# Two gated graph layers, normalisation and a power-of-two weighted neighbour sum

A Trainium2 kernel in raw Bass, and a series of changes to it. Each change is traced through the code, then its result is given.

The kernel streams a 4096 by 4096 adjacency matrix through seven `stream` slots, two 128-row tiles per load, and the tensor engine multiplies them with node states into PSUM accumulators. For each of eight node chunks per layer, `combine` adds the two accumulator halves into `mx`, `gates` writes four gate terms into the banks `rz_ps` and `n_ps`, and the scalar and vector engines form the new state. In the first pass the vector engine also marks the edges, and `chain` turns them into codes that `expand` makes into bf16 weights. During and after the second layer, `share` multiplies these weights with the split supports into the eight banks of `end_ps`, which are the same banks that the earlier stages used. Each engine runs its own program in one block, and counted semaphores such as `pair_used`, `gates_done`, `rz_made`, `h_made` and `block_done` order them.

## The inputs

The reference program's inputs, by name, type and shape:

~~~text
x: float32 [4096, 64]
adj: float32 [4096, 4096]
L0_gnn_W1: float32 [64, 64]
L0_gnn_wih1: float32 [192, 64]
L0_gnn_whh1: float32 [192, 64]
L0_gnn_bih1: float32 [192]
L0_gnn_bhh1: float32 [192]
L0_gnn_W2: float32 [64, 64]
L0_gnn_wih2: float32 [192, 64]
L0_gnn_whh2: float32 [192, 64]
L0_gnn_bih2: float32 [192]
L0_gnn_bhh2: float32 [192]
L1_gnn_weight: float32 [64, 64]
L1_gnn_bias: float32 [64]
~~~

## The kernel

This version passes the check below. Parts that the changes do not touch are left out, as marked.

~~~python
from contextlib import ExitStack
import concourse.bass as bass
from concourse import mybir
F32 = mybir.dt.float32
BF16 = mybir.dt.bfloat16
F16 = mybir.dt.float16
U8 = mybir.dt.uint8
U16 = mybir.dt.uint16
I32 = mybir.dt.int32
U32 = mybir.dt.uint32
ALU = mybir.AluOpType
ACT = mybir.ActivationFunctionType
AX_X = mybir.AxisListType.X
P = 128
N = 4096
D = 64
CW = 512
NCH = N // CW
KT = CW // P
NT = N // P
NP = NT // 2
PW = 2 * CW
SLOTS = 7
NEIGH = 100
GUARD = NT // 2
EDGE_BIT = 7
CODE_ZERO = (1 << EDGE_BIT) + GUARD
CODE_SHIFT = 27
EXP_ONE = 1 << 23
EPS = 1e-5
ROOT = 0.125
SET_POOL = 14
HW = CW // 2
BLK = KT * CW
TRI = (0, 0, 2, 3, 4, 4, 4, 5)
KEPT = range(2, 6)
BY_TURNS = [0, 8, 1, 9, 2, 10, 3, 11, 4, 12, 5, 13, 6, 14, 7, 15]
PAIRS = [list(range(NP)), list(range(NP)),
         [0, 4, 1, 5, 8, 9, 10, 11, 6, 12, 7, 13, 2, 14, 3, 15],
         [0, 8, 1, 9, 2, 10, 3, 11, 6, 12, 7, 13, 4, 14, 5, 15],
         BY_TURNS, BY_TURNS, BY_TURNS,
         [0, 10, 1, 11, 2, 12, 3, 13, 4, 14, 5, 6, 7, 15, 8, 9]]
QUADS = [(slice(0, 2), slice(2, 4), slice(4, 6), slice(6, 8))] * 2 + \
    [(slice(0, 4, 2), slice(4, 6), slice(1, 4, 2), slice(6, 8))] + \
    [(slice(0, 2), slice(4, 6), slice(2, 4), slice(6, 8))] * 4 + \
    [(slice(0, 2), slice(5, 7), slice(2, 4), slice(4, 8, 3))]
NEED = [(8, 12, 16)] * 2 + [(8, 15, 16)] * 5 + [(8, 13, 16)]
TURN = [(0, 10), (0, 11), (0, 12), (0, 13), (1, 8), (1, 9), (1, 10), (1, 11), (1, 12),
        (0, 14), (0, 15)]
LOADS = [(b, q) for b in range(NCH) for q in PAIRS[b]] + [(NCH + s, q) for s, q in TURN] + [(NCH + 1, q) for q in (13, 14, 15)] + \
        [(NCH + s, q) for s in range(2, NCH) for q in range(2 * TRI[NCH - 1 - s], NP)]
LOAD_AT = {pair: n for n, pair in enumerate(LOADS)}
USED = [1 + max(n for n, (g, q) in enumerate(LOADS) if g == step) for step in range(2 * NCH)]
COMBINE = (0, 0, 0, 0, 0, 0, 0, 0)
GATES, SIG, TT, TANH, NEWH, RELU, NODE, TO_MID = 2, 2, 4, 5, 5, 6, 8, 9
FOLD, TO_BF, COUNT, START = 1, 3, 5, 6
KEEP, KEEP_ADD = 9, 10
EARLY = NCH - 2
CHAIN_EARLY = {6: {12: 1, 14: 1}, 7: {9: 1, 12: 1}}
N_EARLY = sum(sum(n.values()) for n in CHAIN_EARLY.values())
ALONG_PAIRS = {1: 12, 2: 12, 3: 12, 4: 12, 5: 12, 6: 13}
FIRST = [NCH * NP, *(NCH * NP + len(TURN) + sum(ALONG_PAIRS[u] for u in range(1, t))
                     for t in range(1, NCH))]
STATE_AT = [FIRST[1] - 1, *(n + SLOTS for n in FIRST[1:NCH - 1]), len(LOADS)]
RES_AT = [FIRST[1], *(n + SLOTS + 3 for n in FIRST[1:NCH - 1]), len(LOADS)]
ALONG = 4
ORDER = [(t - 2, i) for t in range(2, 7) for i in range(ALONG)] + \
    [(0, 4), (1, 4), (2, 4), (3, 4), (4, 4), (5, 0), (5, 1), (5, 2), (5, 3),
     (0, 5), (1, 5), (2, 5), (3, 5), (6, 0), (6, 1), (6, 2), (6, 3), (5, 4), (6, 4), (4, 5),
     (7, 0), (7, 1), (7, 2), (7, 3), (7, 4), (5, 5), (6, 5), (7, 5)] + \
    [(j, 6) for j in range(NCH)] + [(j, 7) for j in range(NCH)]
GATES_END, NODES_END = [(0, 4), (0, 5)], [(3, 4), (3, 5)]
AT = {block: n for n, block in enumerate(ORDER)}
RING = 5 * ALONG
NODE_AT = {1: 5, 2: 3, 3: 3, 4: 3, 5: 3, 6: 3}
SHARE_AT = {2: (0, 1, 4, 6), 3: (0, 1, 4, 6), 4: (0, 1, 4, 6), 5: (0, 1, 4, 6), 6: (0, 1, 4, 6)}
AHEAD = [(0, 4), (1, 4), (0, 5), (2, 4), (1, 5), (3, 4), (2, 5), (4, 4), (3, 5)]
REST = [block for block in ORDER[RING:] if block not in AHEAD]
PLACES = ["w0", "w1"] + [f"s{i}" for i in range(SLOTS)] + ["m"] + [f"d{i}" for i in range(1, 10)]
AGAIN = ["w0", "w1", "m"] + [f"d{i}" for i in range(1, 10)]
PLACE = {block: ("w0", "w1", "x" if n < 3 * ALONG else "k")[n % 3]
         for n, block in enumerate(ORDER[:RING])}
PLACE.update({block: f"d{n}" for n, block in zip((1, 3, 2, 5, 4, 7, 6, 9, 8), AHEAD)})
PLACE.update({block: (PLACES + AGAIN + AGAIN)[n] for n, block in enumerate(REST)})
BY_DVE = [REST[n] for n in (4, 6, 8, 10, 12, 14, 15, 17, 18, 20, 22, 24, 26, 28, 30, 32, 34)]
BY_ACT = [(0, 0), (0, 1), (0, 2), (0, 3), (1, 0), (1, 1), (1, 2), AHEAD[0]] + \
# ... lines 87 to 90 left out
ACT_EXPANDS = {1: (0, 0, 3), 2: (1, 1, 3), 3: (1, 1, 4), 4: (1, 1, 4), 5: (1, 1, 4),
               6: (1, 1, 3), 7: (1, 1, 2), 8: (1, 1, 3)}
DVE_EXPANDS = {1: (0, 0, 0), 2: (0, 0, 0), 3: (0, 0, 0), 4: (0, 0, 0), 5: (0, 0, 0), 6: (0, 0, 0),
               7: (0, 0, 3), 8: (2, 1, 4)}
ACT_END = (1, 1, 1, 1, 1, 1, 1, 0)
DVE_END = (1, 1, 1, 1, 1, 1, 1, 0)
def place_free(block):
    place = PLACE[block]
    before = [n for n in range(AT[block]) if PLACE[ORDER[n]] == place]
    if place[0] == "d":
        before.append(AT[int(place[1:]) // 2, 1 if int(place[1:]) % 2 else 3])
    return max(before) + 1 if before else 0
PLACE_USED = {f"s{i}": 1 + max(n for n in range(len(LOADS)) if n % SLOTS == i)
# ... lines 104 to 106 left out
AT_BI, AT_BH, AT_BNI, AT_BNH = AT_WT + D, AT_WT + D + 4, AT_WT + D + 8, AT_WT + D + 10
CONSTS = AT_BNH + 2
OUT_ACT = (0, 2, 4)
def tile_step(j, k):
    return 4 * j + 3 - k + (j > 3)
def chain_tiles(first, last):
    return [(n // KT, KT - 1 - n % KT) for n in range(first, last)]
def codes_count(j, k, late=True):
    n = KT * j + KT - 1 - k
    return n + 1 + (N_EARLY if late else 0)
CHAIN = [chain_tiles(*x) for x in ((0, 4), (4, 8), (8, 12), (12, 16), (16, 20), (20, 25), (25, 30),
                                   (30, 32), (32, 32))]
def build(nc, adj_t, x_t, x_pairs, w1, consts, bias, out):
    with ExitStack() as ctx:
        def sb(name, shape, dt):
            return ctx.enter_context(nc.sbuf_tensor(name, shape, dt))
        def sem(name):
            return ctx.enter_context(nc.semaphore(name))
# ... lines 125 to 168 left out
        ident2 = sb("ident2", [P, D], F32)
        to_x1s = sb("to_x1s", [P, 2 * P], F32)
        centre = sb("centre", [P, D], F32)
        tri = sb("tri", [P, P], BF16)
        code_bias = sb("code_bias", [P, 1], F32)
        start_bias = sb("start_bias", [P, 1], F32)
        m_acc = [ctx.enter_context(nc.psum_tensor(f"m_acc{i}", [P, CW], F32)) for i in range(2)]
        rz_ps, n_ps = [ctx.enter_context(nc.psum_tensor(name, [P, CW], F32))
                       for name in ("rz_ps", "n_ps")]
        r_ps, z_ps, nh_ps, ni_ps = rz_ps[:, 0:HW], n_ps[:, 0:HW], rz_ps[:, HW:CW], n_ps[:, HW:CW]
        node_ps = rz_ps
        out_ps = [ctx.enter_context(nc.psum_tensor(f"out{i}", [P, CW], F32)) for i in range(4)]
        count_ps, spare_ps = out_ps[0:2], out_ps[3]
        end_ps = out_ps + [m_acc[0], m_acc[1], n_ps, rz_ps]
        def m2_bank(b):
            return out_ps[2 + b % 2]
        def acc_bank(g):
            return m2_bank(2 * NCH - 1 - g) if g in (NCH, NCH + 1) else m_acc[g % 2]
        def kept_part(b):
            half = slice((b % 2) * D, (b % 2 + 1) * D)
            other = slice((1 - b % 2) * D, (2 - b % 2) * D)
            return half, other, (b - KEPT[0]) // 2
        def state_of(g):
            return hx[:, bass.ts(g if g < NCH else 2 * NCH - 1 - g, HW)]
        def block(j, i):
            at = ((NCH - 1 - j) * NCH + NCH - 1 - i) * BLK
            return codes[:, at:at + BLK]
        def dead(n):
            at = ((NCH - 1 - n // 2) * NCH + ALONG + 2 * (n % 2)) * BLK
            return codes[:, at:at + 2 * BLK]
        def weights(j, i):
            place = PLACE[j, i]
            n = int(place[1:] or 0)
            if place[0] == "w":
                return wexp[:, n, :]
            if place[0] == "s":
                return stream[:, n, :].bitcast(BF16)
            if place[0] == "d":
                return dead(n).bitcast(BF16)
            if place == "x":
                return s_in[:, NT * D // 2:].bitcast(BF16)
            if place == "k":
                return kept[:, :, :].rearrange("p a i -> p (a i)").bitcast(BF16)
            return s_mid[:, N // 4:N // 2].bitcast(BF16)
        def support(j):
            if j < 2:
                return sup_0[:, j]
            if j < 6:
                at = dead(0).bitcast(F16)[:, (j - 2) * CW:(j - 1) * CW]
            else:
                at = s_mid[:, 0:CW].bitcast(F16)[:, (j - 6) * CW:(j - 5) * CW]
            return at.rearrange("p (k h d) -> p k h d", h=2, d=D)
        def edges(c, b, first, n):
            at = (c * NCH + b) * BLK + first * CW
            return codes[:, at:at + n * CW]
        def quads(b, which):
            return codes[:, :].bitcast(U16).rearrange(
                "p (c b e) -> p c b e", c=NCH, b=NCH)[:, which, b, :]
        def tile_edges(c, k, dt):
            at = c * NCH * BLK
            return codes[:, at:at + NCH * BLK].bitcast(dt).rearrange(
                "p (b k i) -> p b k i", b=NCH, k=KT)[:, :, k, :]
        def running(n, dt):
            return run[n % 2][:, :].bitcast(dt).rearrange("p (b i) -> p b i", b=NCH)
        def halves(ps):
            return ps[:, :].rearrange("p (k h d) -> p k h d", h=2, d=D)
        def x1b_nodes(i):
            return x1b[:, i * KT * D:(i + 1) * KT * D].rearrange("p (k d) -> p k d", d=D)
        x_in = [sem(f"x_in{i}") for i in range(NCH)]
        w1_in, consts_loaded = sem("w1_in"), sem("consts_loaded")
        adj_in = [sem(f"adj_in{i}") for i in range(SLOTS)]
        pair_used, mask_made, sum_made = sem("pair_used"), sem("mask_made"), sem("sum_made")
        s_bf_made, count_done, start_made = sem("s_bf_made"), sem("count_done"), sem("start_made")
        guarded, run_made, codes_made = sem("guarded"), sem("run_made"), sem("codes_made")
        xw_done, xw_copied = sem("xw_done"), sem("xw_copied")
        high_copied, m_ready = sem("high_copied"), sem("m_ready")
        m2_copied, m2_kept = sem("m2_copied"), sem("m2_kept")
        state_in, gates_done = sem("state_in"), sem("gates_done")
        rz_made = sem("rz_made")
        t_made, n_made, d_made, h_made = sem("t_made"), sem("n_made"), sem("d_made"), sem("h_made")
        node_done, s_mid_made = sem("node_done"), sem("s_mid_made")
        x_c_in, sq_made, sums_of_sq = sem("x_c_in"), sem("sq_made"), sem("sums_of_sq")
        var_made, rstd_made, x1_made = sem("var_made"), sem("rstd_made"), sem("x1_made")
        bias_centred, x1b_made = sem("bias_centred"), sem("x1b_made")
        sup_high, sup_made = sem("sup_high"), sem("sup_made")
        by_act, by_dve, block_done = sem("by_act"), sem("by_dve"), sem("block_done")
        half_made, y_made = sem("half_made"), sem("y_made")
        o_by_act, o_by_dve = sem("o_by_act"), sem("o_by_dve")
        out_stored = sem("out_stored")
        set_pool, set_dve, scale_made = sem("set_pool"), sem("set_dve"), sem("scale_made")
        w_max_made, bound_done = sem("w_max_made"), sem("bound_done")
        w_s_done, w_s_made, to_sup_done = sem("w_s_done"), sem("w_s_made"), sem("to_sup_done")
        to_sup_made = sem("to_sup_made")
        blk = ctx.enter_context(nc.Block())
        @blk.sync
        def _(sp):
            def load_x(c):
                at = slice(c * HW, (c + 1) * HW)
                sp.dma_start(hx[:, at], x_pairs[:, at]).then_inc(x_in[c], 16)
            def load(n):
                g, q = LOADS[n]
                if n >= SLOTS:
                    sp.wait_ge(pair_used, n - SLOTS + 1)
                    if n - SLOTS < NCH * NP:
                        sp.wait_ge(mask_made, n - SLOTS + 1)
                sp.dma_start(stream[:, n % SLOTS, :], adj_t[g if g < NCH else 2 * NCH - 1 - g, q])\
                    .then_inc(adj_in[n % SLOTS], 16)
            def state1(g):
                if g > 0:
                    sp.wait_ge(gates_done, g)
                sp.dma_start(mx[D:P, :], x_t[:, bass.ts(g, CW)]).then_inc(state_in, 16)
            def state2(s):
                ch, g = NCH - 1 - s, NCH + s
                sp.wait_ge(gates_done, g)
                if s == 0:
                    sp.wait_ge(h_made, NCH)
                for e in range(2):
                    sp.dma_start(mx[D:P, e * HW:(e + 1) * HW],
                                 state_of(g)[e * D:(e + 1) * D, :]).then_inc(state_in, 16)
            def load_res(s):
                ch, g = NCH - 1 - s, NCH + s
                if s > 0:
                    sp.wait_ge(h_made, g)
                sp.dma_start(x_res[:, :], x_pairs[:, bass.ts(ch, HW)]).then_inc(x_c_in, 16)
            sp.dma_start(w_1[:, :], w1).then_inc(w1_in, 16)
            load_x(0)
# ... lines 295 to 313 left out
            for i in range(NCH):
                if i in OUT_ACT:
                    sp.wait_ge(o_by_act, OUT_ACT.index(i) + 1)
                else:
                    sp.wait_ge(o_by_dve, i + 1 - sum(a < i for a in OUT_ACT))
# ... lines 319 to 321 left out
        def _(pe):
            def x_w1(c):
                pe.wait_ge(x_in[c], 16)
                if c == 0:
                    pe.wait_ge(w1_in, 16)
                if c >= 2:
                    pe.wait_ge(xw_copied, c - 1)
                for k in range(2):
                    last = nc.tensor.matmul((rz_ps, n_ps)[c % 2][:, k * P:(k + 1) * P],
                                            hx[:, (c * 2 + k) * P:(c * 2 + k + 1) * P],
                                            w_1[:, :], start=True, stop=True)
                last.then_inc(xw_done, 1)
            def pair(n, q, state, to, start, stop):
                for u in range(2):
                    t = 2 * q + u
                    last = nc.tensor.matmul(to[D * u:D * (u + 1), :], state[:, t * D:(t + 1) * D],
                                            stream[:, n % SLOTS, u * CW:(u + 1) * CW],
                                            start=start[u], stop=stop)
                return last
            def product1(b, q):
# ... lines 342 to 345 left out
                if q in twice:
                    first = q == twice[0]
                    pe.wait_ge(s_mid_made, q // 2 + 1)
                    if first:
                        if b == 3:
                            pe.wait_ge(to_sup_made, 4)
                        if b - 2 in KEPT:
                            pe.wait_ge(m2_kept, KEPT.index(b - 2) + 1)
                    last = pair(n, q, s_mid, m2_bank(b), [first] * 2, q == twice[-1] and b in KEPT)
                last.then_inc(pair_used, 1)
            def product2(s, q):
                g, ch = NCH + s, NCH - 1 - s
                n = LOAD_AT[g, q]
                first = s >= 2 and q == 2 * TRI[ch]
                pe.wait_ge(s_mid_made, q // 2 + 1)
                if first:
                    pe.wait_ge(m_ready, s + 5 if s < 4 else s + 7)
                    if ch in KEPT:
                        half, _, at = kept_part(ch)
                        pe.wait_ge(m2_kept, len(KEPT))
                        nc.tensor.matmul(acc_bank(g)[half, :], ident2[half, :], kept[half, at, :],
                                         start=True, stop=False)
                pe.wait_ge(adj_in[n % SLOTS], 16 * (n // SLOTS + 1))
                starts = [first and not (ch in KEPT and ch % 2 == u) for u in range(2)]
                pair(n, q, s_mid, acc_bank(g), starts, n == USED[g] - 1).then_inc(pair_used, 1)
            def count(b):
                pe.wait_ge(s_bf_made, b + 1)
                if b >= 2:
                    pe.wait_ge(start_made, b - 1)
                nc.tensor.matmul(count_ps[b % 2][:, :], tri[:, :], s_bf[:, :],
                                 start=True, stop=True).then_inc(count_done, 1)
            def gates(g):
                layer = g // NCH
                pe.wait_ge(m_ready, g + 1)
                pe.wait_ge(state_in, 16 * (g + 1) if g < NCH else 16 * NCH + 32 * (g - NCH + 1))
                if g > 0:
                    pe.wait_ge(h_made, g)
                    if layer == 0 or g == NCH:
                        pe.wait_ge(s_mid_made, g)
                    else:
                        pe.wait_ge(x1_made, g - NCH)
                for part, to in enumerate((rz_ps, n_ps)):
                    for e in range(2):
                        nc.tensor.matmul(to[e * D:(e + 1) * D, 0:HW],
                                         w_rz[layer][:, part * D:(part + 1) * D],
                                         mx[:, e * HW:(e + 1) * HW], start=True, stop=True)
                for e in range(2):
                    for part, to in enumerate((rz_ps, n_ps)):
                        rows = slice((1 - part) * D, (2 - part) * D)
                        last = nc.tensor.matmul(to[e * D:(e + 1) * D, HW:CW],
                                                w_n[layer][rows, part * D:(part + 1) * D],
                                                mx[rows, e * HW:(e + 1) * HW],
                                                start=True, stop=True)
                last.then_inc(gates_done, 1)
            def node(g):
                layer = g // NCH
                pe.wait_ge(h_made, g + 1)
                if layer:
                    pe.wait_ge(to_sup_made, 4)
                h, rhs, n = (h_c, to_x1s, 2 * D) if layer else (state_of(g), w_2, D)
                to = node_ps[:, 0:KT * n].rearrange("p (e k n) -> p k e n", e=2, n=n)
                for k in range(2):
                    last = nc.tensor.matmul(to[:, k], h[:, k * P:(k + 1) * P], rhs[:, :],
                                            start=True, stop=True)
                last.then_inc(node_done, 1)
            def share(j, i):
                first, last_j = j == 0, j == NCH - 1
                pe.wait_ge(sup_made, j + 1)
                if (j, i) in BY_DVE:
                    pe.wait_ge(by_dve, BY_DVE.index((j, i)) + 1)
                else:
                    pe.wait_ge(by_act, BY_ACT.index((j, i)) + 1)
                if first:
                    if i < 2:
                        pe.wait_ge(start_made, NCH)
                    elif i < 4:
                        pe.wait_ge(m_ready, NCH + 4 - i)
                    elif i < 6:
                        pe.wait_ge(m_ready, 2 * NCH - 5 + i)
                    elif i == 6:
                        pe.wait_ge(t_made, 2 * 2 * NCH)
                    else:
                        pe.wait_ge(x1_made, NCH)
                w, half = weights(j, i), support(j)
                for t in range(KT):
                    for k in range(KT):
                        last = nc.tensor.matmul(end_ps[i][:, t * P:(t + 1) * P],
                                                w[:, k * CW + t * P:k * CW + (t + 1) * P],
                                                half[:, k, :, :], start=first and t + k == 0,
                                                stop=last_j and t + k == 2 * KT - 2)
                last.then_inc(block_done, 1)
            def pass1(b):
                for q in range(NP):
                    if q == 0 and b >= 2:
                        pe.wait_ge(m_ready, b - 1)
                    if b == 0 and q % 2 == 0:
                        if 0 < q < NP - 2:
# ... lines 443 to 447 left out
                    if b == 0 and q == 11:
                        pe.wait_ge(w_max_made, 1)
                        nc.tensor.matmul(spare_ps[:, 0:1], ones_f[:, :], w_max[0:D, 0:1],
                                         start=True, stop=True).then_inc(bound_done, 1)
                    if b > 0:
                        if q == GATES:
# ... lines 454 to 458 left out
                    if b == 1 and q == 3:
                        pe.wait_ge(scale_made, 1)
                        nc.tensor.matmul(spare_ps[0:D, 0:D], w_t[0:D, :], centre_s[0:D, :],
                                         start=True, stop=True).then_inc(w_s_done, 1)
                    if b == 1 and q == 11:
                        pe.wait_ge(w_s_made, 1)
                        for rows in (slice(0, D), slice(D, P)):
                            last = nc.tensor.matmul(spare_ps[rows, D:2 * D], centre[0:D, :],
                                                    w_s[:, :], start=True, stop=True)
                        last.then_inc(to_sup_done, 1)
            x_w1(0)
            pe.wait_ge(set_pool, SET_POOL)
            for b in range(NCH):
                pass1(b)
            for n, (s, q) in enumerate(TURN):
                product2(s, q)
                if n == 1:
                    gates(NCH - 1)
                if n == 2:
                    count(NCH - 1)
                if n == 5:
                    node(NCH - 1)
            def chunk2(t, first):
                gates(NCH + t - 1)
                for n in range(ALONG_PAIRS[t] + 1):
                    if n == NODE_AT[t]:
                        node(NCH + t - 1)
                    if t >= 2 and n in SHARE_AT[t]:
                        share(t - 2, SHARE_AT[t].index(n))
                    if n < ALONG_PAIRS[t]:
                        g, q = LOADS[first + n]
                        product2(g - NCH, q)
            for t in range(1, NCH - 1):
                chunk2(t, FIRST[t])
            for n in range(RING, len(ORDER)):
                if ORDER[n] in GATES_END:
                    gates(2 * NCH - 2 + GATES_END.index(ORDER[n]))
                if ORDER[n] in NODES_END:
                    node(2 * NCH - 2 + NODES_END.index(ORDER[n]))
                share(*ORDER[n])
        @blk.scalar
        def _(act):
            def high(g):
                act.wait_ge(pair_used, USED[g])
                if g > 0:
                    act.wait_ge(m_ready, g)
                if g - 1 in KEPT:
                    act.wait_ge(m2_kept, KEPT.index(g - 1) + 1)
                nc.scalar.activation(m_high[0:D, :], acc_bank(g)[D:P, :], ACT.Copy)\
                    .then_inc(high_copied, 1)
            def keep_copy(b):
                half, other, _ = kept_part(b)
                act.wait_ge(pair_used, USED[b])
                act.wait_ge(m_ready, b + 1)
                nc.scalar.activation(m_high[half, :], m2_bank(b)[other, :], ACT.Copy)\
                    .then_inc(m2_copied, 1)
            def to_bf(b):
                act.wait_ge(sum_made, 6 * (b + 1))
                if b > 0:
                    act.wait_ge(count_done, b)
                nc.scalar.activation(s_bf[:, :], sums[:, 0:CW // 2].bitcast(U8), ACT.Copy)\
                    .then_inc(s_bf_made, 1)
            def sigmoids(g):
                layer = g // NCH
                for part in range(2):
                    act.wait_ge(gates_done, g + 1)
                    if g > 0:
                        act.wait_ge(d_made, 3 * g)
                    nc.scalar.activation(rz[:, bass.ts(part, HW)], (r_ps, z_ps)[part], ACT.Sigmoid,
                                         bias=b_rz[:, 2 * layer + part:2 * layer + part + 1])\
                        .then_inc(rz_made, 1)
            def tanh(g):
                layer = g // NCH
                act.wait_ge(t_made, 2 * (g + 1))
                nc.scalar.activation(n_g[:, :], t_n[:, :], ACT.Tanh,
                                     bias=b_ni[:, layer:layer + 1]).then_inc(n_made, 1)
            def relu(g):
                act.wait_ge(d_made, 3 * (g + 1))
                nc.scalar.activation(state_of(g), t_n[:, :], ACT.Relu).then_inc(h_made, 1)
            def to_s_mid(c):
                act.wait_ge(node_done, c + 1)
                nc.scalar.activation(s_mid[:, bass.ts(c, KT * D)], node_ps[:, 0:KT * D], ACT.Copy)\
                    .then_inc(s_mid_made, 1)
            def start_run(b):
                act.wait_ge(count_done, b + 1)
                nc.scalar.activation(run[0][:, bass.ts(b, CW)], count_ps[b % 2][:, :], ACT.Relu,
                                     bias=start_bias[:, :]).then_inc(start_made, 1)
            def square(s):
                act.wait_ge(node_done, NCH + s + 1)
                if s > 0:
                    act.wait_ge(sums_of_sq, s)
                nc.scalar.activation(sq[:, :, :], halves(node_ps)[:, :, 0, :], ACT.Square,
                                     scale=ROOT).then_inc(sq_made, 1)
            def split_high(s):
                act.wait_ge(x1_made, s + 1)
                if s == 2:
                    act.wait_ge(block_done, AT[0, 3] + 1)
                if s == 6:
                    act.wait_ge(pair_used, len(LOADS))
                nc.scalar.activation(support(s)[:, :, 0, :], sup_f, ACT.Copy).then_inc(sup_high, 1)
            def expand(j, i):
                act.wait_ge(codes_made, codes_count(j, 0))
                if place_free((j, i)):
                    act.wait_ge(block_done, place_free((j, i)))
                if PLACE[j, i] in PLACE_USED:
                    act.wait_ge(pair_used, PLACE_USED[PLACE[j, i]])
                nc.scalar.activation(weights(j, i).bitcast(U16), block(j, i), ACT.Relu,
                                     bias=code_bias[:, :], scale=float(P)).then_inc(by_act, 1)
            act.wait_ge(set_pool, SET_POOL)
            act.wait_ge(set_dve, 3)
            for b in range(1, NCH):
                for q in range(NP):
# ... lines 571 to 595 left out
            def expand_next(n):
                nonlocal made
                for _ in range(n):
                    expand(*BY_ACT[made])
                    made += 1
# ... lines 601 to 612 left out
            for i in range(NCH):
                act.wait_ge(y_made, i + 1)
                nc.scalar.activation(ysq[:, i], y[:, i], ACT.Square, scale=ROOT)\
                    .then_inc(sq_made, 1)
                expand_next(ACT_END[i])
                if i - 2 in OUT_ACT:
                    b = i - 2
                    act.wait_ge(rstd_made, NCH + b + 1)
                    for k in range(KT):
                        last = nc.scalar.activation(o_n[:, b, k, :], y[:, b, k, :],
                                                    ACT.Copy, scale=rstd[:, b, k:k + 1])
                    last.then_inc(o_by_act, 1)
        @blk.gpsimd
        def _(pool):
# ... lines 627 to 646 left out
            def to_rstd(n, r):
                pool.wait_ge(var_made, n + 1)
                nc.gpsimd.tensor_tensor(rstd[:, r, :], var[:, r, :], mhalf[:, :], ALU.pow)                    .then_inc(rstd_made, 1)
# ... lines 650 to 654 left out
        def _(dve):
            def xw_copy(c):
                dve.wait_ge(xw_done, c + 1)
                at = s_in[:, c * KT * D:(c + 1) * KT * D]
                nc.vector.tensor_copy(
                    at.rearrange("p (h k d) -> p k h d", h=2, k=2),
                    (rz_ps, n_ps)[c % 2][:, 0:KT * D].rearrange("p (k h d) -> p k h d", h=2, k=2))\
                    .then_inc(xw_copied, 1)
            def weight_max():
                dve.wait_ge(consts_loaded, 16 * 2)
                nc.vector.tensor_reduce(w_max[0:D, 0:1], w_t[0:D, :], AX_X, ALU.max,
                                        apply_absolute_value=True).then_inc(w_max_made, 1)
            def constants():
                dve.wait_ge(bound_done, 1)
# ... lines 669 to 687 left out
            def centre_bias():
                nc.vector.tensor_reduce(stat[:, 0, :], bias_b[:, :, :], AX_X, ALU.add)\
                    .then_inc(bias_centred, 1)
                dve.wait_ge(bias_centred, 1)
                nc.vector.tensor_scalar(stat[:, 1, :], stat[:, 0, :], -1.0 / D, None, ALU.mult)\
                    .then_inc(bias_centred, 1)
                dve.wait_ge(bias_centred, 2)
                nc.vector.tensor_tensor(bias_b[:, :, :], bias_b[:, :, :],
                                        stat[:, 1, :].unsqueeze(2).to_broadcast([P, KT, D]),
                                        ALU.add).then_inc(bias_centred, 1)
            def mask(b, q):
                n, p = b * NP + q, PAIRS[b][q]
                dve.wait_ge(adj_in[n % SLOTS], 16 * (n // SLOTS + 1))
                nc.vector.tensor_scalar(edges(p // 2, b, 2 * (p % 2), 2), stream[:, n % SLOTS, :],
                                        0.0, None, ALU.not_equal).then_inc(mask_made, 1)
            def sum_quads(b, part):
                to = sums.rearrange("p (c e) -> p c e", c=2)
                dve.wait_ge(mask_made, b * NP + NEED[b][part])
                if part == 0:
                    if b > 0:
                        dve.wait_ge(s_bf_made, b)
                    left, right = quads(b, QUADS[b][0]), quads(b, QUADS[b][1])
                else:
                    dve.wait_ge(sum_made, 6 * b + part)
                    left, right = to, quads(b, QUADS[b][part + 1])
                nc.vector.tensor_tensor(to, left, right, ALU.add).then_inc(sum_made, 1)
            def fold_sums(b):
                for step, n in enumerate((2 * CW, CW, CW // 2)):
                    dve.wait_ge(sum_made, 6 * b + 3 + step)
                    nc.vector.tensor_tensor(sums[:, 0:n], sums[:, 0:n], sums[:, n:2 * n], ALU.add)\
                        .then_inc(sum_made, 1)
            def guard(late):
                dve.wait_ge(start_made, NCH if late else EARLY)
                at = run[0][:, EARLY * CW:] if late else run[0][:, 0:EARLY * CW]
                nc.vector.tensor_scalar(at.bitcast(U16), at.bitcast(U16), float(GUARD * 257),
                                        None, ALU.add).then_inc(guarded, 1)
            def chain(j, k, late=True):
                c, n, i = NCH - 1 - j, tile_step(j, k), codes_count(j, k, late)
                to = slice(0, NCH) if KT * j + KT - 1 - k >= N_EARLY else \
                    slice(EARLY, NCH) if late else slice(0, EARLY)
                if n == 0:
                    dve.wait_ge(guarded, 2 if late else 1)
                if i > 1:
                    dve.wait_ge(run_made, i - 1 + (j > 3))
                    dve.wait_ge(codes_made, i - 1)
                if (j, k) != (NCH - 1, 0):
                    nc.vector.tensor_tensor(running(n + 1, U16)[:, to], running(n, U16)[:, to],
                                            tile_edges(c, k, U16)[:, to], ALU.subtract)\
                        .then_inc(run_made, 1)
                    dve.wait_ge(run_made, i + (j > 3))
                at = tile_edges(c, k, U32)[:, to]
                nc.vector.scalar_tensor_tensor(at, at, EDGE_BIT, running(n, U32)[:, to],
                                               ALU.logical_shift_left, ALU.bitwise_or)\
                    .then_inc(codes_made, 1)
                if (j, k) == (3, 0):
                    dve.wait_ge(codes_made, i)
                    nc.vector.tensor_scalar(run[(n + 2) % 2][:, :], run[(n + 1) % 2][:, :],
                                            float(GUARD), None, ALU.max).then_inc(run_made, 1)
            def keep_add(b):
                half, _, at = kept_part(b)
                dve.wait_ge(m2_copied, KEPT.index(b) + 1)
                nc.vector.tensor_tensor(kept[half, at, :], m2_bank(b)[half, :], m_high[half, :],
                                        ALU.add).then_inc(m2_kept, 1)
            def combine(g):
                dve.wait_ge(pair_used, USED[g])
                dve.wait_ge(high_copied, g + 1)
                if g > 0:
                    dve.wait_ge(gates_done, g)
                nc.vector.tensor_tensor(mx[0:D, :], acc_bank(g)[0:D, :], m_high[0:D, :], ALU.add)\
                    .then_inc(m_ready, 1)
            def n_input(g):
                layer = g // NCH
                dve.wait_ge(rz_made, 2 * g + 1)
                dve.wait_ge(gates_done, g + 1)
                if g > 0:
                    dve.wait_ge(h_made, g)
                nc.vector.scalar_tensor_tensor(t_n[:, :], nh_ps, b_nh[:, layer:layer + 1],
                                               r_g, ALU.add, ALU.mult).then_inc(t_made, 1)
                dve.wait_ge(t_made, 2 * g + 1)
                dve.wait_ge(rz_made, 2 * g + 2)
                nc.vector.tensor_tensor(t_n[:, :], t_n[:, :], ni_ps, ALU.add)\
                    .then_inc(t_made, 1)
            def new_h(g):
                dve.wait_ge(rz_made, 2 * g + 2)
                dve.wait_ge(t_made, 2 * g + 2)
                nc.vector.tensor_tensor(zh, state_of(g), z_g, ALU.mult).then_inc(d_made, 1)
                dve.wait_ge(n_made, g + 1)
                nc.vector.scalar_tensor_tensor(t_n[:, :], z_g, -1.0, n_g[:, :], ALU.add, ALU.mult)\
                    .then_inc(d_made, 1)
                dve.wait_ge(d_made, 3 * g + 2)
                nc.vector.tensor_tensor(t_n[:, :], zh, t_n[:, :], ALU.subtract).then_inc(d_made, 1)
            def residual(g):
                dve.wait_ge(d_made, 3 * (g + 1))
                dve.wait_ge(x_c_in, 16 * (g - NCH + 1))
                dve.wait_ge(node_done, g)
                nc.vector.scalar_tensor_tensor(h_c[:, :], t_n[:, :], 0.0, x_res[:, :],
                                               ALU.max, ALU.add).then_inc(h_made, 1)
            early = 0
            xw_copy(0)
            for b in range(NCH):
                for q in range(NP):
# ... lines 789 to 818 left out
                    if b == 1 and q == 13:
                        dve.wait_ge(to_sup_done, 1)
                        for e in range(2):
# ... lines 822 to 824 left out
                            nc.vector.tensor_copy(to_x1s[rows, e * P + D:(e + 1) * P],
                                                  spare_ps[rows, D:2 * D]).then_inc(to_sup_made, 1)
            def sum_squares(n, r, src):
                dve.wait_ge(sq_made, n + 1)
                if n > 0:
                    dve.wait_ge(var_made, min(n, NCH))
                nc.vector.tensor_reduce(stat[:, r, :], src, AX_X, ALU.add).then_inc(sums_of_sq, 1)
            def add_eps(n, r):
                dve.wait_ge(sums_of_sq, n + 1)
                nc.vector.tensor_scalar(var[:, r, :], stat[:, r, :], EPS, None, ALU.add)                    .then_inc(var_made, 1)
            def make_x1s(s):
                dve.wait_ge(rstd_made, s + 1)
                if s > 0:
                    dve.wait_ge(sup_made, s)
                    dve.wait_ge(x1b_made, s)
                nc.vector.tensor_tensor(x1s[:, :, :, :].rearrange("p k h d -> p k (h d)"),
                                        node_ps[:, :].rearrange("p (k n) -> p k n", k=KT),
                                        rstd[:, 0, :].unsqueeze(2).to_broadcast([P, KT, 2 * D]),
                                        ALU.mult).then_inc(x1_made, 1)
            def add_bias(s):
                dve.wait_ge(x1_made, s + 1)
                dve.wait_ge(bias_centred, 3)
                if s == NCH // 2:
                    dve.wait_ge(block_done, 1 + max(n for n in range(RING) if PLACE[ORDER[n]] == "x"))
                nc.vector.tensor_tensor(x1b_nodes(s), x1, bias_b[:, :, :], ALU.add)\
                    .then_inc(x1b_made, 1)
            def split_low(s):
                dve.wait_ge(sup_high, s + 1)
                nc.vector.tensor_tensor(support(s)[:, :, 1, :], sup_f, support(s)[:, :, 0, :],
                                        ALU.subtract).then_inc(sup_made, 1)
            def expand(j, i):
                dve.wait_ge(codes_made, codes_count(j, 0))
                if place_free((j, i)):
                    dve.wait_ge(block_done, place_free((j, i)))
                if PLACE[j, i] in PLACE_USED:
                    dve.wait_ge(pair_used, PLACE_USED[PLACE[j, i]])
                nc.vector.tensor_scalar(weights(j, i).bitcast(U16), block(j, i), float(P),
                                        -float(P * CODE_ZERO), ALU.mult, ALU.add)\
                    .then_inc(by_dve, 1)
            made = 0
            def expand_next(n):
                nonlocal made
                for _ in range(n):
                    expand(*BY_DVE[made])
                    made += 1
# ... lines 870 to 872 left out
            new_h(NCH - 1)
            guard(True)
            for j, k in CHAIN[0]:
                chain(j, k)
            combine(NCH)
            for t in range(1, NCH + 1):
                g = NCH + t - 1
                n_input(g)
                new_h(g)
                residual(g)
                if t < NCH:
                    combine(g + 1)
                for j, k in CHAIN[t][:1]:
                    chain(j, k)
                expand_next(DVE_EXPANDS[t][0])
                sum_squares(t - 1, 0, sq[:, :, :])
                add_eps(t - 1, 0)
                for j, k in CHAIN[t][1:2]:
                    chain(j, k)
                expand_next(DVE_EXPANDS[t][1])
                make_x1s(t - 1)
                add_bias(t - 1)
                split_low(t - 1)
                for j, k in CHAIN[t][2:]:
                    chain(j, k)
                expand_next(DVE_EXPANDS[t][2])
            def scale_out(i):
                dve.wait_ge(rstd_made, NCH + i + 1)
                nc.vector.tensor_tensor(o_n[:, i], y[:, i],
                                        rstd[:, i, :].unsqueeze(2).to_broadcast([P, KT, D]),
                                        ALU.mult).then_inc(o_by_dve, 1)
            def end_part(i, part):
                return halves(end_ps[i])[:, :, part, :]
            for i in range(NCH + 2):
# ... lines 907 to 923 left out
def kernel(x, adj, L0_gnn_W1, L0_gnn_wih1, L0_gnn_whh1, L0_gnn_bih1, L0_gnn_bhh1, L0_gnn_W2,
# ... lines 925 to 952 left out
    arrays = {
# ... lines 954 to 959 left out
        "bias": np.tile(np.asarray(L1_gnn_bias), (P, KT)),
    }
    nc = bacc.Bacc("TRN2", target_bir_lowering=False, num_devices=1, dynamic_dma_scratch_size=1024)
    aps = {name: nc.dram_tensor(f"in_{name}", a.shape, mybir.dt.from_np(a.dtype),
                                kind="ExternalInput").ap() for name, a in arrays.items()}
    out = nc.dram_tensor("out_nodes", (N, D), F32, kind="ExternalOutput").ap()
# ... lines 966 to 969 left out
~~~

## The check

Each version is built for the chip and then run in the instruction-level simulator with its race detector on. The run must end, and the outputs must be finite and agree with the reference within bounds. A version can fail by a data race (a PSUM bank conflict among them), a semaphore race, a deadlock, NaN or inf, wrong values, a read of memory that it has not written, or a refusal by the build. The simulator fills memory that was never written with NaN and refuses most reads of bytes that still belong to an earlier tile.

## Change 1, to the kernel above

This one passes the check and is taken as given; a later change starts from it.

~~~diff
--- before.py
+++ after.py
@@ -175,7 +175,6 @@
         m_acc = [ctx.enter_context(nc.psum_tensor(f"m_acc{i}", [P, CW], F32)) for i in range(2)]
         rz_ps, n_ps = [ctx.enter_context(nc.psum_tensor(name, [P, CW], F32))
                        for name in ("rz_ps", "n_ps")]
-        r_ps, z_ps, nh_ps, ni_ps = rz_ps[:, 0:HW], n_ps[:, 0:HW], rz_ps[:, HW:CW], n_ps[:, HW:CW]
         node_ps = rz_ps
         out_ps = [ctx.enter_context(nc.psum_tensor(f"out{i}", [P, CW], F32)) for i in range(4)]
         count_ps, spare_ps = out_ps[0:2], out_ps[3]
@@ -243,7 +242,7 @@
         xw_done, xw_copied = sem("xw_done"), sem("xw_copied")
         high_copied, m_ready = sem("high_copied"), sem("m_ready")
         m2_copied, m2_kept = sem("m2_copied"), sem("m2_kept")
-        state_in, gates_done = sem("state_in"), sem("gates_done")
+        state_in, rz_done, gates_done = sem("state_in"), sem("rz_done"), sem("gates_done")
         rz_made = sem("rz_made")
         t_made, n_made, d_made, h_made = sem("t_made"), sem("n_made"), sem("d_made"), sem("h_made")
         node_done, s_mid_made = sem("node_done"), sem("s_mid_made")
@@ -384,19 +383,15 @@
                         pe.wait_ge(s_mid_made, g)
                     else:
                         pe.wait_ge(x1_made, g - NCH)
-                for part, to in enumerate((rz_ps, n_ps)):
-                    for e in range(2):
-                        nc.tensor.matmul(to[e * D:(e + 1) * D, 0:HW],
-                                         w_rz[layer][:, part * D:(part + 1) * D],
-                                         mx[:, e * HW:(e + 1) * HW], start=True, stop=True)
-                for e in range(2):
-                    for part, to in enumerate((rz_ps, n_ps)):
-                        rows = slice((1 - part) * D, (2 - part) * D)
-                        last = nc.tensor.matmul(to[e * D:(e + 1) * D, HW:CW],
-                                                w_n[layer][rows, part * D:(part + 1) * D],
-                                                mx[rows, e * HW:(e + 1) * HW],
-                                                start=True, stop=True)
-                last.then_inc(gates_done, 1)
+                for to, w, done in ((rz_ps, w_rz[layer], rz_done), (n_ps, w_n[layer], gates_done)):
+                    for part in range(2):
+                        for e in range(2):
+                            last = nc.tensor.matmul(to[e * D:(e + 1) * D, bass.ts(part, HW)],
+                                                    w[:, part * D:(part + 1) * D],
+                                                    mx[:, e * HW:(e + 1) * HW],
+                                                    start=True, stop=True)
+                        if part:
+                            last.then_inc(done, 1)
             def node(g):
                 layer = g // NCH
                 pe.wait_ge(h_made, g + 1)
@@ -521,10 +516,11 @@
             def sigmoids(g):
                 layer = g // NCH
                 for part in range(2):
-                    act.wait_ge(gates_done, g + 1)
+                    act.wait_ge(rz_done, g + 1)
                     if g > 0:
                         act.wait_ge(d_made, 3 * g)
-                    nc.scalar.activation(rz[:, bass.ts(part, HW)], (r_ps, z_ps)[part], ACT.Sigmoid,
+                    nc.scalar.activation(rz[:, bass.ts(part, HW)], rz_ps[:, bass.ts(part, HW)],
+                                         ACT.Sigmoid,
                                          bias=b_rz[:, 2 * layer + part:2 * layer + part + 1])\
                         .then_inc(rz_made, 1)
             def tanh(g):
@@ -761,11 +757,10 @@
                 dve.wait_ge(gates_done, g + 1)
                 if g > 0:
                     dve.wait_ge(h_made, g)
-                nc.vector.scalar_tensor_tensor(t_n[:, :], nh_ps, b_nh[:, layer:layer + 1],
+                nc.vector.scalar_tensor_tensor(t_n[:, :], n_ps[:, 0:HW], b_nh[:, layer:layer + 1],
                                                r_g, ALU.add, ALU.mult).then_inc(t_made, 1)
                 dve.wait_ge(t_made, 2 * g + 1)
-                dve.wait_ge(rz_made, 2 * g + 2)
-                nc.vector.tensor_tensor(t_n[:, :], t_n[:, :], ni_ps, ALU.add)\
+                nc.vector.tensor_tensor(t_n[:, :], t_n[:, :], n_ps[:, HW:CW], ALU.add)\
                     .then_inc(t_made, 1)
             def new_h(g):
                 dve.wait_ge(rz_made, 2 * g + 2)
@@ -880,15 +875,13 @@
                 n_input(g)
                 new_h(g)
                 residual(g)
-                if t < NCH:
-                    combine(g + 1)
-                for j, k in CHAIN[t][:1]:
+                for j, k in CHAIN[t][:2]:
                     chain(j, k)
                 expand_next(DVE_EXPANDS[t][0])
                 sum_squares(t - 1, 0, sq[:, :, :])
                 add_eps(t - 1, 0)
-                for j, k in CHAIN[t][1:2]:
-                    chain(j, k)
+                if t < NCH:
+                    combine(g + 1)
                 expand_next(DVE_EXPANDS[t][1])
                 make_x1s(t - 1)
                 add_bias(t - 1)
~~~

## Change 2, to the kernel above

This one passes the check and is taken as given; a later change starts from it.

~~~diff
--- before.py
+++ after.py
@@ -38,27 +38,27 @@
 PAIRS = [list(range(NP)), list(range(NP)),
          [0, 4, 1, 5, 8, 9, 10, 11, 6, 12, 7, 13, 2, 14, 3, 15],
          [0, 8, 1, 9, 2, 10, 3, 11, 6, 12, 7, 13, 4, 14, 5, 15],
-         BY_TURNS, BY_TURNS, BY_TURNS,
-         [0, 10, 1, 11, 2, 12, 3, 13, 4, 14, 5, 6, 7, 15, 8, 9]]
+         BY_TURNS, BY_TURNS] + [[0, 10, 1, 11, 2, 12, 3, 13, 4, 14, 5, 6, 7, 15, 8, 9]] * 2
 QUADS = [(slice(0, 2), slice(2, 4), slice(4, 6), slice(6, 8))] * 2 + \
     [(slice(0, 4, 2), slice(4, 6), slice(1, 4, 2), slice(6, 8))] + \
-    [(slice(0, 2), slice(4, 6), slice(2, 4), slice(6, 8))] * 4 + \
-    [(slice(0, 2), slice(5, 7), slice(2, 4), slice(4, 8, 3))]
-NEED = [(8, 12, 16)] * 2 + [(8, 15, 16)] * 5 + [(8, 13, 16)]
-TURN = [(0, 10), (0, 11), (0, 12), (0, 13), (1, 8), (1, 9), (1, 10), (1, 11), (1, 12),
-        (0, 14), (0, 15)]
-LOADS = [(b, q) for b in range(NCH) for q in PAIRS[b]] + [(NCH + s, q) for s, q in TURN] + [(NCH + 1, q) for q in (13, 14, 15)] + \
+    [(slice(0, 2), slice(4, 6), slice(2, 4), slice(6, 8))] * 3 + \
+    [(slice(0, 2), slice(5, 7), slice(2, 4), slice(4, 8, 3))] * 2
+NEED = [(8, 12, 16)] * 2 + [(8, 15, 16)] * 4 + [(8, 13, 16)] * 2
+TURN = [(0, 10), (0, 11), (0, 12), (0, 13), (1, 10), (1, 11), (1, 12), (0, 14), (0, 15),
+        (1, 13), (1, 14), (1, 15)]
+LOADS = [(b, q) for b in range(NCH) for q in PAIRS[b]] + [(NCH + s, q) for s, q in TURN] + \
         [(NCH + s, q) for s in range(2, NCH) for q in range(2 * TRI[NCH - 1 - s], NP)]
 LOAD_AT = {pair: n for n, pair in enumerate(LOADS)}
 USED = [1 + max(n for n, (g, q) in enumerate(LOADS) if g == step) for step in range(2 * NCH)]
 COMBINE = (0, 0, 0, 0, 0, 0, 0, 0)
 GATES, SIG, TT, TANH, NEWH, RELU, NODE, TO_MID = 2, 2, 4, 5, 5, 6, 8, 9
 FOLD, TO_BF, COUNT, START = 1, 3, 5, 6
-KEEP, KEEP_ADD = 9, 10
+KEEP, KEEP_ADD, GUARD_AT = 9, 10, 10
 EARLY = NCH - 2
-CHAIN_EARLY = {6: {12: 1, 14: 1}, 7: {9: 1, 12: 1}}
+CHAIN_EARLY = {6: {10: 1, 11: 1, 12: 1, 14: 1}, 7: {5: 1, 8: 1, 10: 1, 12: 1}}
+BY_SIGN = {6: (8, 9, 11, 13, 14), 7: (1, 8, 9, 11, 13, 14)}
 N_EARLY = sum(sum(n.values()) for n in CHAIN_EARLY.values())
-ALONG_PAIRS = {1: 12, 2: 12, 3: 12, 4: 12, 5: 12, 6: 13}
+ALONG_PAIRS = {1: 11, 2: 12, 3: 12, 4: 12, 5: 12, 6: 11}
 FIRST = [NCH * NP, *(NCH * NP + len(TURN) + sum(ALONG_PAIRS[u] for u in range(1, t))
                      for t in range(1, NCH))]
 STATE_AT = [FIRST[1] - 1, *(n + SLOTS for n in FIRST[1:NCH - 1]), len(LOADS)]
~~~

## Change 3, on top of change 1

~~~diff
--- before.py
+++ after.py
@@ -875,13 +875,15 @@
                 n_input(g)
                 new_h(g)
                 residual(g)
-                for j, k in CHAIN[t][:2]:
+                if t < NCH:
+                    combine(g + 1)
+                for j, k in CHAIN[t][:1]:
                     chain(j, k)
                 expand_next(DVE_EXPANDS[t][0])
                 sum_squares(t - 1, 0, sq[:, :, :])
                 add_eps(t - 1, 0)
-                if t < NCH:
-                    combine(g + 1)
+                for j, k in CHAIN[t][1:2]:
+                    chain(j, k)
                 expand_next(DVE_EXPANDS[t][1])
                 make_x1s(t - 1)
                 add_bias(t - 1)
~~~

The change moves `combine(g + 1)` back to directly after `residual(g)` and puts the second chain tile of each step behind `add_eps`. Two things are to be checked: whether the `pair_used`, `high_copied` and `gates_done` counts awaited by `combine` are reached without the later vector work, and whether no scalar `expand` ahead of `square` needs the `codes_made` count of the delayed tile.

For steps 1 to 7 `combine(g + 1)` waits for `pair_used` at `USED[g + 1]`: 142, 150, 158, 168, 180, 196, 212. Pairs 139 to 141 open `chunk2(1)`, and each later count is reached inside `chunk2(t - 1)`. `gates_done` at `g + 1` was already awaited by `n_input(g)`. `high(g + 1)` waits for the same pairs and the preceding `combine`. The vector lines now behind `combine` raise `codes_made`, `run_made`, `sums_of_sq` and `var_made`. Of the last three, the scalar queue awaits only `sums_of_sq` at t, in `square(t)`, which needs `residual(g + 1)` first. None of these holds `combine` back.

A scalar `expand` waits for `codes_made` at `codes_count(j, 0)`, which is 4j + 8. The delayed tiles bring 10, 14, 18, 22, 26, 31 and 36, the first tiles 9, 13, 17, 21, 25, 30 and 35. Only 36 is awaited, for row 7. `BY_DVE` leaves the scalar engine (7, 0) and (7, 2), which need `block_done` at 30 and 31. Those shares follow `gates(15)`, which needs `x1_made` at 7 and `m_ready` at 16, so in the version it starts from both expansions already stand behind `square(6)` and `high(15)`.

Verdict: it passes the check.

Result: the version passed the check.

## Change 4, on top of change 2

~~~diff
--- before.py
+++ after.py
@@ -73,7 +73,7 @@
 AT = {block: n for n, block in enumerate(ORDER)}
 RING = 5 * ALONG
 NODE_AT = {1: 5, 2: 3, 3: 3, 4: 3, 5: 3, 6: 3}
-SHARE_AT = {2: (0, 1, 4, 6), 3: (0, 1, 4, 6), 4: (0, 1, 4, 6), 5: (0, 1, 4, 6), 6: (0, 1, 4, 6)}
+SHARE_AT = {t: (0, 0, 3, 3) for t in range(2, 7)}
 AHEAD = [(0, 4), (1, 4), (0, 5), (2, 4), (1, 5), (3, 4), (2, 5), (4, 4), (3, 5)]
 REST = [block for block in ORDER[RING:] if block not in AHEAD]
 PLACES = ["w0", "w1"] + [f"s{i}" for i in range(SLOTS)] + ["m"] + [f"d{i}" for i in range(1, 10)]
@@ -384,8 +384,8 @@
                         pe.wait_ge(s_mid_made, g)
                     else:
                         pe.wait_ge(x1_made, g - NCH)
-                for part, to in enumerate((rz_ps, n_ps)):
-                    for e in range(2):
+                for e in range(2):
+                    for part, to in enumerate((rz_ps, n_ps)):
                         nc.tensor.matmul(to[e * D:(e + 1) * D, 0:HW],
                                          w_rz[layer][:, part * D:(part + 1) * D],
                                          mx[:, e * HW:(e + 1) * HW], start=True, stop=True)
~~~

The change sets every `SHARE_AT` entry to `(0, 0, 3, 3)` and makes the first four matmuls of `gates` alternate between `rz_ps` and `n_ps`. Two things are to be checked: whether `chunk2` still issues `share(t - 2, i)` once for each of the four values of `i`, and whether every region of `rz_ps` and `n_ps` is complete when `gates_done` rises.

The loop in `chunk2` meets n = 0 and n = 3 once each, and `SHARE_AT[t].index(n)` returns the first match, 0 and 2. So `share(t - 2, 0)` and `share(t - 2, 2)` are issued, and `share(t - 2, 1)` and `share(t - 2, 3)` never are. `chunk2(2)` leaves `block_done` at 2 instead of 4, and `share(1, 0)` in `chunk2(3)` makes it 3.

Block (1, 2) has `ORDER` index 6 and place `w0`, last used by index 3, so its scalar `expand` waits for `block_done` at 4. The next increment is `share(1, 2)`, which itself waits for `by_act` at 7, that same `expand`. It also stands behind `node(10)`. `ACT_EXPANDS` gives the seventh block to step 2, so `sigmoids(10)` queues behind it, `n_input(10)` waits for `rz_made` at 21, `residual(10)` cannot raise `h_made` to 11, and `node(10)` waits for that 11. The circle is closed.

The eight matmuls of `gates` write eight separate regions. The Trainium skill (TensorE: Matmul & The Clock Gate) states that matmuls complete in program order, so `gates_done` on the last covers them all.

Verdict: it deadlocks.

Result: the version deadlocked.

~~~text
DeadlockException: Deadlock detected!
simulate(): machine quiescent with 18 timeline(s) still parked — deadlock:
  core 0 I-1654: parked on SemWait { wait: SyncWait { sync_type: semaphore, id: 138, ant_name: Some("h_made"), wait_mode: sem_ge_imm, wait_value: Some(11), wait_reg: None }, receive_overhead_ns: 12 }
  core 0 I-3069: parked on SemWait { wait: SyncWait { sync_type: semaphore, id: 153, ant_name: Some("block_done"), wait_mode: sem_ge_imm, wait_value: Some(4), wait_reg: None }, receive_overhead_ns: 8 }
  core 0 I-3071: parked on DeviceAcquire { device: Engine { engine: Activation, component: WAIT_STAGE }, role: OTHER, parts: DeviceParts { mask: 65535, mode: 0 } }
[cut]
~~~

## Change 5, to the kernel above

~~~diff
--- before.py
+++ after.py
@@ -384,8 +384,8 @@
                         pe.wait_ge(s_mid_made, g)
                     else:
                         pe.wait_ge(x1_made, g - NCH)
-                for part, to in enumerate((rz_ps, n_ps)):
-                    for e in range(2):
+                for e in range(2):
+                    for part, to in enumerate((rz_ps, n_ps)):
                         nc.tensor.matmul(to[e * D:(e + 1) * D, 0:HW],
                                          w_rz[layer][:, part * D:(part + 1) * D],
                                          mx[:, e * HW:(e + 1) * HW], start=True, stop=True)
@@ -764,7 +764,6 @@
                 nc.vector.scalar_tensor_tensor(t_n[:, :], nh_ps, b_nh[:, layer:layer + 1],
                                                r_g, ALU.add, ALU.mult).then_inc(t_made, 1)
                 dve.wait_ge(t_made, 2 * g + 1)
-                dve.wait_ge(rz_made, 2 * g + 2)
                 nc.vector.tensor_tensor(t_n[:, :], t_n[:, :], ni_ps, ALU.add)\
                     .then_inc(t_made, 1)
             def new_h(g):
~~~

The change makes the first four matmuls of `gates` alternate between `rz_ps` and `n_ps`, and removes the `rz_made` wait before the addition of `ni_ps` in `n_input`. Two things are to be checked: whether the scalar read of `z_ps` and the vector read of `ni_ps` may overlap in one bank, and whether the last `z_ps` read still precedes the first `share` into `end_ps[6]`.

`z_ps` is `n_ps[:, 0:HW]` and `ni_ps` is `n_ps[:, HW:CW]`. `n_ps` is `[P, CW]` in fp32, 2048 bytes per partition, so both halves lie in one bank, and both reads cover all 128 partitions. `sigmoids(g)` reads `r_ps`, raising `rz_made` to 2g + 1, and then `z_ps`, raising it to 2g + 2. `n_input(g)` waits for 2g + 1 and `gates_done`, and its second instruction now waits only for `t_made` at 2g + 1. At g = 0 the vector engine has therefore waited, of the two reads in `sigmoids(0)`, for the `r_ps` read alone, and nothing orders its read of `ni_ps` against the scalar read of `z_ps`. The Trainium skill (PSUM — Partial Sum Buffer) states that two engines on one bank and quadrant collide, read against read and disjoint columns included, and that the data come back wrong.

`share(0, 6)` waits for `t_made` at 32, which no longer implies `rz_made` at 32. It stands in `ORDER` behind `share(7, 0)`, which waits for `sup_made` at 8. `split_low(7)` follows `new_h(15)`, which waits for `rz_made` at 32, so this order holds. The collision in `n_input` remains.

Verdict: it fails with a data race.

Result: the version failed with a data race.

~~~text
PsumBankConflict: PSUM bank conflict (core 0): DVE READ(n_ps) and the earlier Activation READ(n_ps) both use PSUM bank 3, partitions 0-31, and nothing orders them: the earlier instruction is Activation instruction #3 and engine DVE is only synchronized with Activation instructions through #2. Two engines may not access one 2048-byte PSUM bank within the same 32-partition quadrant at the same time, reads included and whether or not their bytes overlap (here partitions 0-127 on Activation and 0-127 on DVE): the bank is one single-ported RAM per partition and the hardware does not arbitrate. On trn2 the NEFF runs to completion and NRT reports TRAINIUM_NC_ERROR_TYPE_PSUM_COLLISION (NRT_EXEC_COMPLETED_WITH_ERR, code 1004), a colliding read can return corrupted data and a colliding Activation or DVE write is mostly dropped; measured for every pairing of a PE write, an Activation read or write and a DVE read or write in one block, clean across quadrants and across banks. Order the two with a semaphore wait, or put them on different banks. (neuron-cc's scheduler fences such pairs, in a pass concourse does not run; Tile serializes the accesses to each PSUM bank.)
[cut]
~~~
